# A change to a kernel

A Trainium2 kernel in Tile. Each change is traced through the code before it is run; then its result is given, and at the end why.

## The kernel

This version passes the check below. Parts that the changes do not touch are left out, as marked.

~~~python
from contextlib import ExitStack, contextmanager
import concourse.bass as bass
import concourse.tile as tile
from concourse import mybir
from concourse._compat import with_exitstack
from concourse.masks import make_identity
F32 = mybir.dt.float32
BF16 = mybir.dt.bfloat16
AF = mybir.ActivationFunctionType
ALU = mybir.AluOpType
AX = mybir.AxisListType
PSUM = bass.MemoryType.PSUM
P = 128
MASKED = -1.0e30
LN_EPS = 1e-5
class PartPool:
    pool = None
    def tile(self, *args, **kw):
        return self.pool.tile(*args, **kw)
PLACE = {
    "ist": -760, "inr": -1190, "inn": -370, "ina": -1429, "sh": -500, "sd": -790, "sp": -410,
    "sa": -690, "qk0": -320, "sq0": -480, "cs0": -570, "ad0": -190, "qk1": -240, "sq1": -390,
# ... lines 23 to 31 left out
    def __init__(self, banks):
        self.banks, self.tile, self.users = banks, None, []
    def __getitem__(self, at):
        return self.tile[at]
class Banks:
    def __init__(self, n, make):
        self.held, self.make = [None] * n, make
# ... lines 39 to 51 left out
class Step:
    def __init__(self, kind, engine, cost, rank, trace, needs, slots, after):
        self.kind, self.engine, self.cost, self.rank = kind, engine, cost, rank
        self.trace, self.needs, self.slots, self.after = trace, needs, slots, after
        self.start = self.end = self.then = None
class Plan:
    SIGNAL = 0.2
    AHEAD = 110
    WHILE = 0.0
    def __init__(self, tc, nc):
        self.tc, self.nc = tc, nc
        self.steps, self.wrote, self.read = [], {}, {}
        self.last = {}
# ... lines 65 to 100 left out
    def trace(self, s):
# ... lines 102 to 109 left out
        for ins in list(block)[n:]:
            prev = self.last.get(ins.engine)
            if prev is not None:
                self.tc.add_manual_dep(
# ... lines 114 to 121 left out
        todo = sorted(self.steps, key=lambda s: s.rank)
# ... lines 123 to 166 left out
):
    nc = tc.nc
    B, T, C = x.shape
    NB = T // P
    L = wqkv.shape[0]
    INNER = wo.shape[1]
    DH = q_scale.shape[1]
    H = INNER // DH
    HID = w2.shape[1]
    NHC = (HID + P - 1) // P
    hsz = [min(P, HID - c * P) for c in range(NHC)]
    WIN = 64
    QL = w_dq.shape[0]
    KVL = w_uk.shape[1]
    MH = 16
    MD = C // MH
    MSCALE = float(MD) ** -0.5
    const = ctx.enter_context(tc.tile_pool(name="const", bufs=1))
    sm = ctx.enter_context(tc.tile_pool(name="sm", bufs=2))
    wk, lw, lp, lc = (PartPool() for _ in range(4))
    psum = {}
    @contextmanager
    def part(work, **bufs):
        with ExitStack() as stack:
            for k, n in bufs.items():
                psum[k] = stack.enter_context(
                    tc.tile_pool(name=f"ps_{k}", bufs=n, space=PSUM)
                )
            for name, pool, n in work:
                pool.pool = stack.enter_context(tc.tile_pool(name=name, bufs=n))
            yield
    WORK_F = [("wk", wk, 1)]
    WORK_L = [("lw", lw, 2), ("lp", lp, 12), ("lc", lc, 1)]
    def tr_bank(name):
        return psum["tr"].tile([P, 512], F32, tag="tr", name=name)
    def mm_bank(name):
        return psum["mm"].tile([P, 512], F32, tag="mm", name=name)
    def pair_banks(name):
        return psum["s"].tile([P, 2, 512], F32, tag="sc", name=name)
    X = const.tile([P, B, NB, C], F32, name="X")
    Y = const.tile([P, B, NB, C], F32, name="Y")
    for b in range(B):
        nc.sync.dma_start(out=X[:, b], in_=x[b].rearrange("(n p) c -> p n c", p=P))
    def load(shape, src, name, eng):
        t = const.tile(shape, F32, name=name)
        eng.dma_start(out=t, in_=src)
        return t
    setup = ExitStack()
    rot_sb = setup.enter_context(tc.tile_pool(name="setup", bufs=1)).tile(
# ... lines 216 to 218 left out
    qk_sc = const.tile([P, L, 2, DH], F32, name="qk_sc")
# ... lines 220 to 224 left out
    for l in range(L):
# ... lines 226 to 232 left out
        t = const.tile([P, NHC, C], F32, name=f"w2{l}")
# ... lines 234 to 244 left out
    NCOL = 2 * NHC + 2
    def b1_col(l, half, c):
        k = l * NCOL + half * NHC + c
        return cols_sb[: hsz[c], k : k + 1]
    def ln_col(l, k):
        k = l * NCOL + 2 * NHC + k
        return cols_sb[:, k : k + 1]
    ident = const.tile([P, P], F32, name="ident")
    make_identity(nc, ident)
    ident16 = const.tile([P, P], BF16, name="ident16")
    nc.gpsimd.tensor_copy(ident16, ident)
    bands = []
    for first in (True, False):
        band = const.tile([P, 4, P], BF16, name=f"band{int(first)}")
        nc.gpsimd.memset(band, 0.0)
        for half in (0, WIN):
# ... lines 261 to 269 left out
        if first:
            nc.gpsimd.memset(band[:, :, :WIN], MASKED)
        bands.append(band)
    tabs = []
    HD = DH // 2
    for l in range(L):
        t = const.tile([P, 4, NB, DH], F32, name=f"tab{l}")
        for s in range(2):
            g = qk_sc[:, l, s]
            nc.vector.tensor_mul(
                t[:, 2 * s], rot_sb[:, 2 * s], g.unsqueeze(1).to_broadcast([P, NB, DH])
            )
            for lo, fr in ((0, HD), (HD, 0)):
                nc.vector.tensor_mul(
                    t[:, 2 * s + 1, :, lo : lo + HD],
                    rot_sb[:, 2 * s + 1, :, lo : lo + HD],
                    g[:, fr : fr + HD].unsqueeze(1).to_broadcast([P, NB, HD]),
                )
        tabs.append(t)
    setup.close()
    tables = []
    def load_exponentials():
        tables[:] = [
            tc.keep_in_program_order(
                nc.scalar.preload_act_table_set("natural_log_exp_and_others")
            ).ins
        ]
    def exponentials():
        return tc.issue_after(tables[0])
    load_exponentials()
    def inverse_root(x, shape, name):
        y = sm.tile(shape, F32, tag=f"ir{shape[1]}", name=f"ir_{name}")
        t = sm.tile(shape, F32, tag=f"irt{shape[1]}", name=f"irt_{name}")
        with exponentials():
            nc.scalar.activation(y, x, AF.Ln)
            nc.scalar.activation(y, y, AF.Exp, scale=-0.5)
        nc.vector.scalar_tensor_tensor(t, y, -0.5, y, ALU.mult, ALU.mult)
        nc.vector.tensor_mul(t, t, x)
        nc.vector.scalar_tensor_tensor(y, t, 1.5, y, ALU.add, ALU.mult)
        return y
    def ln_stats(src, name, late=False):
        st = sm.tile([P, NB, 6], F32, tag="st", name=f"st_{name}")
        mv = sm.tile([P, NB, 2], F32, tag="mv", name=f"mv_{name}")
        rs = sm.tile([P, NB], F32, tag="rs", name=f"rs_{name}")
        for i in range(NB):
            stats = nc.vector.bn_stats(st[:, i], src[:, i])
            if late:
                tc.keep_in_program_order(stats)
            nc.vector.bn_aggr(mv[:, i], st[:, i])
        nc.vector.tensor_scalar(rs, mv[:, :, 1], LN_EPS, None, ALU.add)
        return mv, inverse_root(rs, [P, NB], name)
    def ln_apply(dst, src, name, late=False):
        mv, rs = ln_stats(src, name, late)
        for i in range(NB):
            nc.vector.tensor_scalar(
                dst[:, i], src[:, i], mv[:, i, 0:1], rs[:, i : i + 1], ALU.subtract, ALU.mult
            )
    def transpose_blocks(src, name):
        tp = tr_bank(f"tp_{name}")
        for i in range(NB):
            nc.tensor.transpose(tp[:, i * P : (i + 1) * P], src[:, i], ident)
        return tp
    def ffn(tagname, last):
        plan = Plan(tc, nc)
        def step(kind, engine, cost, at, *args, **kw):
            return plan.step(kind, engine, cost, 100 * at + PLACE[kind], *args, **kw)
        PE, ACT, DVE, POOL, SP = range(5)
        def ring(bufs, pool, shape, tag):
            count = [0]
            def make(k):
                count[0] += 1
                return pool.tile(
                    shape, F32, tag=f"{tag}{k}", name=f"{tag}_{tagname}_{count[0]}"
                )
            return Banks(bufs, make)
# ... lines 345 to 354 left out
        r_qT = ring(2, wk, [P, INNER // P, P], "qT")
        r_pr = ring(3, wk, [P, H, P], "pr")
        r_pT = ring(4, wk, [P, 4, P], "pT")
        r_oT = ring(2, wk, [P, INNER // P, P], "oT")
# ... lines 359 to 374 left out
        def root(x, y, t):
            def first():
                nc.scalar.activation(y.tile, x.tile, AF.Ln)
                nc.scalar.activation(y.tile, y.tile, AF.Exp, scale=-0.5)
            def newton():
                nc.gpsimd.tensor_mul(t.tile, y.tile, y.tile)
                nc.gpsimd.tensor_mul(t.tile, t.tile, x.tile)
                nc.gpsimd.tensor_scalar(t.tile, t.tile, -0.5, 1.5, ALU.mult, ALU.add)
                nc.gpsimd.tensor_mul(y.tile, y.tile, t.tile)
            return first, newton
        def norm(k, w, src, dst, reads, writes, slots):
            st, mv, rs, ns, nt = (Slot(r) for r in (r_st, r_mv, r_rs, r_ns, r_nt))
            def stats():
                for i in range(NB):
                    nc.vector.bn_stats(st[:, i], src()[:, i])
                    nc.vector.bn_aggr(mv[:, i], st[:, i])
                nc.vector.tensor_scalar(rs.tile, mv[:, :, 1], LN_EPS, None, ALU.add)
            first, newton = root(rs, ns, nt)
            def apply():
                for i in range(NB):
                    nc.vector.tensor_scalar(
                        dst()[:, i], src()[:, i], mv[:, i, 0:1], ns[:, i : i + 1],
                        ALU.subtract, ALU.mult,
                    )
# ... lines 399 to 402 left out
        def transposes(src, dst):
            for i in range(NB):
                nc.tensor.transpose(dst[:, i * P : (i + 1) * P], src(i), ident)
        seqs = {}
        def shift(l, b, k):
# ... lines 408 to 410 left out
            tp, hT = Slot(mm), Slot(r_hT)
            half = C // 2
            step("sh", PE, 0.5, k, lambda: transposes(lambda i: Y[:, b, i], tp), y, [tp], [tp], 0.1)
            step(
                "sd", DVE, 0.62, k, lambda: nc.vector.tensor_copy(hT[:half, :], tp[:half, :]),
                [tp], [hT], [tp, hT], 0.1,
            )
            step("sp", POOL, 0.1, k, lambda: nc.gpsimd.memset(hT[half:, 0:1], 0.0), [], [hT], [hT])
            step(
                "sa", ACT, 0.5, k, lambda: nc.scalar.copy(hT[half:, 1:T], tp[half:, 0 : T - 1]),
                [tp], [hT], [tp, hT], 0.1,
            )
            seqs[l, b] = hT, Slot(r_kT), Slot(r_V2), Slot(r_V)
        blk = {}
        def begin(l, b, i, k):
            hT, kT, V2, V = seqs[l, b]
            sq, qk = Slot(r_sq), Slot(r_qk)
            x, y, t, q8 = (Slot(r) for r in (r_sums, r_root, r_half, r_q8))
            def project(ps, at):
                nc.tensor.matmul(
                    ps.tile, lhsT=hT[:, i * P : (i + 1) * P],
                    rhs=wqkv_sb[l][:, at * INNER : (at + 1) * INNER], start=True, stop=True,
                )
            for s in range(2):
                ps, c1, s1 = Slot(mm), Slot(r_c), Slot(r_s)
                def turned(s=s, ps=ps, c1=c1, s1=s1):
                    psv = ps.tile.rearrange("p (h d) -> p h d", d=DH)
                    nc.vector.tensor_mul(
                        c1.tile, psv, tabs[l][:, 2 * s, i].unsqueeze(1).to_broadcast([P, H, DH])
                    )
                    nc.vector.tensor_mul(
                        s1.tile.rearrange("p h (t d) -> p h t d", t=2),
                        psv.rearrange("p h (t d) -> p h t d", t=2)[:, :, ::-1],
                        tabs[l][:, 2 * s + 1, i].rearrange("p (t d) -> p t d", t=2)
                        .unsqueeze(1).to_broadcast([P, H, 2, HD]),
                    )
                step(f"qk{s}", PE, 0.91, k, lambda s=s, ps=ps: project(ps, s), [hT], [ps], [ps, hT], 0.1)
                step(
                    f"sq{s}", ACT, 0.5, k,
# ... lines 450 to 453 left out
                step(
                    f"ad{s}", POOL, 1.28, k,
                    lambda s=s, c1=c1, s1=s1: nc.gpsimd.tensor_add(
                        qk[:, s].rearrange("p (h d) -> p h d", d=DH), c1.tile, s1.tile
                    ),
                    [c1], [(qk, s)], [c1, s1, qk],
                )
            ps = Slot(mm)
            step("v", PE, 0.95, k, lambda: project(ps, 2), [hT], [ps], [ps, hT], 0.1)
            step(
                "vc", ACT, 0.5, k, lambda: nc.scalar.copy(V[:, i], ps.tile),
# ... lines 465 to 476 left out
            def sums():
                nc.vector.tensor_reduce(
                    x.tile, sq.tile.rearrange("p s (h d) -> p (s h) d", d=DH), AX.X, ALU.add
                )
                nc.vector.tensor_scalar(x.tile, x.tile, 1e-24, None, ALU.max)
# ... lines 482 to 485 left out
            def scale_k():
                kv = qk[:, 1].rearrange("p (h d) -> p h d", d=DH)
                nc.gpsimd.tensor_mul(
                    kv, kv, y[:, H:].unsqueeze(2).to_broadcast([P, H, DH])
                )
            step(
                "km", POOL, 1.05, k, scale_k, [(y, 1), (qk, 1)], [(qk, 2)], [y, qk],
            )
            step(
                "q8", POOL, 0.25, k,
                lambda: nc.gpsimd.tensor_scalar(q8.tile, y[:, :H], 8.0, None, ALU.mult),
                [(y, 1)], [q8], [y, q8],
            )
            blk[l, b, i] = qk, q8
        def turn(l, b, i, k):
# ... lines 501 to 503 left out
            for s in range(2):
                tp = Slot(mm)
                step(
                    f"tq{s}", PE, 0.5, k,
                    lambda s=s, tp=tp: transposes(
                        lambda pr: qk[:, s, pr * P : (pr + 1) * P], tp
                    ),
                    [(qk, 2 * s)], [tp], [qk, tp], 0.1,
                )
                d, key = (kT, (kT, i)) if s else (qT, qT)
                step(
                    f"tc{s}", ACT, 0.5, k,
                    lambda s=s, tp=tp: nc.scalar.copy(
                        kT[:, :, i * P : (i + 1) * P] if s else qT.tile,
                        tp.tile.rearrange("p (r t) -> p r t", t=P),
                    ),
# ... lines 520 to 522 left out
        def scores(l, b, i, k):
            qT, q8 = blk[l, b, i]
            kT = seqs[l, b][1]
            sc, pr = Slot(pairs), Slot(r_pr)
            nm, sums, inv = Slot(r_max), Slot(r_sum), Slot(r_inv)
            def products():
                sv = sc.tile.rearrange("p r (u w) -> p r u w", w=P)
                quarters = [
                    (r, w, slice(r * DH, (r + 1) * DH), slice(w * WIN, (w + 1) * WIN))
                    for r in range(2) for w in range(2)
                ]
                for r, w, rows, cols_ in quarters:
                    nc.tensor.matmul(
                        sv[cols_, r], lhsT=ident16[rows, rows],
                        rhs=bands[1 if i + w else 0][rows],
                        start=True, stop=False, skip_group_check=True,
                    )
                for u in range(H // 2):
                    for r, w, rows, cols_ in quarters:
                        k0 = i * P + (w - 1) * WIN
                        cut = WIN if k0 < 0 else 0
                        nc.tensor.matmul(
                            sv[cols_, r, u, cut:],
                            lhsT=qT[rows, u, cols_],
                            rhs=kT[rows, u, k0 + cut : k0 + P],
                            start=False, stop=(u == H // 2 - 1), skip_group_check=True,
                        )
            def maxima():
                sv = sc.tile.rearrange("p r (u w) -> p r u w", w=P)
                nc.vector.tensor_reduce(nm.tile, sv, AX.X, ALU.max, negate=True)
                nc.vector.tensor_mul(
                    nm.tile, nm.tile, q8.tile.rearrange("p (u r) -> p r u", r=2)
                )
            def exponential(g):
                sv = sc.tile.rearrange("p r (u w) -> p r u w", w=P)
                for h in range(g * H // 2, (g + 1) * H // 2):
                    nc.scalar.activation(
                        pr[:, h], sv[:, h % 2, h // 2], AF.Exp,
                        bias=nm[:, h % 2, h // 2 : h // 2 + 1], scale=q8[:, h : h + 1],
                        accum_out=sums[:, h : h + 1],
                    )
            def divide(g):
                heads = slice(g * H // 2, (g + 1) * H // 2)
                nc.gpsimd.tensor_mul(
                    pr[:, heads], pr[:, heads],
                    inv[:, heads].unsqueeze(2).to_broadcast([P, H // 2, P]),
                )
            keys = [(kT, i)] + ([(kT, i - 1)] if i else [])
            step("sc", PE, 1.35, k, products, [qT] + keys, [sc], [qT, kT, sc], 0.1)
            step("mx", DVE, 1.35, k, maxima, [sc, q8], [nm], [sc, q8, nm], 0.0)
            for g in range(2):
                heads = slice(g * H // 2, (g + 1) * H // 2)
                step(
                    f"ex{g}", ACT, 1.77, k, lambda g=g: exponential(g), [sc, nm, q8],
                    [(pr, g)], [sc, nm, q8, pr, sums], 0.1,
                )
                step(
                    f"rc{g}", DVE, 0.17, k,
                    lambda heads=heads: nc.vector.reciprocal(inv[:, heads], sums[:, heads]),
                    [(pr, g)], [(inv, g)], [sums, inv],
                )
                step(
                    f"dv{g}", POOL, 1.05, k, lambda g=g: divide(g), [(inv, g), (pr, g)],
                    [(pr, g + 2)], [inv, pr],
                )
            blk[l, b, i] = pr
        def turn_probabilities(l, b, i, k):
            pr = blk[l, b, i]
            res = []
            for g in range(2):
                tp, pT = Slot(mm), Slot(r_pT)
                step(
                    f"pt{g}", PE, 0.5, k,
                    lambda g=g, tp=tp: transposes(lambda e: pr[:, 4 * g + e], tp),
                    [(pr, g + 2)], [tp], [pr, tp], 0.1,
                )
                step(
                    f"pc{g}", ACT if g else DVE, 0.5 if g else 0.62, k,
                    lambda g=g, tp=tp, pT=pT: (nc.scalar.copy if g else nc.vector.tensor_copy)(
                        pT.tile.rearrange("p e t -> p (e t)"), tp.tile
                    ),
                    [tp], [pT], [tp, pT], 0.1,
                )
                res.append(pT)
            blk[l, b, i] = res
        def values(l, b, i, k):
            pTs = blk[l, b, i]
            _, _, V2, V = seqs[l, b]
            o, oT = Slot(mm), Slot(r_oT)
            def products():
                for u in range(H // 2):
                    for w in range(2):
                        keys = slice(WIN, P) if i + w == 0 else slice(0, P)
                        for r in range(2):
                            h = 2 * u + r
                            nc.tensor.matmul(
                                o[r * DH : (r + 1) * DH,
                                  u * P + w * WIN : u * P + (w + 1) * WIN],
                                lhsT=(V2, V)[w][keys, i, h * DH : (h + 1) * DH],
                                rhs=pTs[h // 4][keys, h % 4, w * WIN : (w + 1) * WIN],
                                start=True, stop=True, skip_group_check=True,
                            )
            step(
                "o", PE, 1.4, k, products, pTs + [(V, i), (V2, i)], [o], [o, V, V2] + pTs, 0.1
            )
            step(
                "oc", ACT, 0.5, k,
                lambda: nc.scalar.copy(oT.tile.rearrange("p r t -> p (r t)"), o.tile),
                [o], [oT], [o, oT], 0.1,
            )
            blk[l, b, i] = oT
        def residual(l, b, i, k):
            oT = blk[l, b, i]
            pw = Slot(mm)
            def products():
                for pr in range(INNER // P):
                    nc.tensor.matmul(
                        pw[:, :C], lhsT=oT[:, pr], rhs=wo_sb[l][:, pr],
                        start=(pr == 0), stop=(pr == INNER // P - 1),
                    )
            step("wo", PE, 0.98, k, products, [oT], [pw], [oT, pw], 0.1)
            step(
                "ya", DVE, 0.27, k,
# ... lines 646 to 648 left out
        def feed_forward(l, b, k):
            y = [("Y", b, i) for i in range(NB)]
            half = C // 2
            hs, fT, u = Slot(r_hs), Slot(r_fT), Slot(r_u)
            def near():
                nc.gpsimd.tensor_copy(hs[:, :, :half], Y[:, b, :, :half])
                nc.gpsimd.memset(hs[0:1, 0, half:], 0.0)
            step("hs", POOL, 0.6, k, near, y, [(hs, 0)], [hs])
            for part, rows in ((1, slice(0, 112)), (4, slice(112, P - 1))):
                step(
                    "hd", SP, 0.75, k,
                    lambda rows=rows: nc.sync.dma_start(
                        out=hs[rows.start + 1 : rows.stop + 1, :, half:],
                        in_=Y[rows, b, :, half:],
                    ),
                    y, [(hs, part)], [hs], 1.8,
                )
            step(
                "he", SP, 0.75, k,
                lambda: nc.sync.dma_start(
                    out=hs[0:1, 1:NB, half:], in_=Y[P - 1 : P, b, 0 : NB - 1, half:]
                ),
                y, [(hs, 2)], [hs], 1.8,
# ... lines 672 to 675 left out
            step(
                "b2", POOL, 1.3, k,
                lambda: nc.gpsimd.tensor_add(
                    Y[:, b], Y[:, b], b2_sb[l].unsqueeze(1).to_broadcast([P, NB, C])
                ),
                y, y, [],
# ... lines 682 to 695 left out
            def gate(ps, at, c):
                nc.tensor.matmul(
                    ps[: hsz[c], :], lhsT=w1_sb[l][:, at + c * P : at + c * P + hsz[c]],
                    rhs=fT.tile, start=True, stop=True,
                )
            def gelu(c):
                tc.keep_in_program_order(nc.scalar.activation(
                    ges[c][: hsz[c]], gates[c][: hsz[c], :], AF.Gelu, bias=b1_col(l, 1, c)
                ))
                if c == NHC - 1:
                    load_exponentials()
# ... lines 707 to 712 left out
            for c in range(NHC):
                s = step(
                    "ge", ACT, 0.6 if 0 < c < NHC - 1 else 1.9, k, lambda c=c: gelu(c),
                    gates, [ges[c]], [gates[c], ges[c]], 0.1, [front] if front else (),
                )
                if front is not None:
                    front.then = s
                front = s
# ... lines 721 to 732 left out
            def out_products():
                for i in range(NB):
                    for c in range(NHC):
                        nc.tensor.matmul(
                            po[:, i * C : (i + 1) * C],
                            lhsT=u[: hsz[c], c, i * P : (i + 1) * P],
                            rhs=w2_sb[l][: hsz[c], c],
                            start=(c == 0), stop=(c == NHC - 1),
                        )
            step("po", PE, 2.78, k, out_products, [u], [po], [u, po], 0.1)
            res = Slot(r_hs) if l == L - 1 and last else None
            def update():
                nc.vector.tensor_add(
                    Y[:, b], Y[:, b], po.tile.rearrange("p (n c) -> p n c", c=C)
                )
            step("y2", DVE, 0.65, k, update, [po] + y, y, [po])
            if l == L - 1:
                step(
                    "fi", DVE, 0.65, k,
                    lambda: nc.vector.scalar_tensor_tensor(
                        res.tile if last else X[:, b], Y[:, b], 0.5, X[:, b], ALU.mult, ALU.add
                    ),
                    y, [res if last else ("X", b)], [res] if last else [],
                )
                if last:
# ... lines 758 to 776 left out
    def unit_bank(name):
        return psum["s"].tile([P, 512], F32, tag="sc", name=name)
    def latent_weights():
        pa = unit_bank("pa_lat")
        nc.tensor.matmul(pa[:QL, :KVL], lhsT=wuq_sb, rhs=wuk_sb, start=True, stop=True)
        a = const.tile([QL, KVL], F32, name="a_lat")
        nc.vector.tensor_copy(a, pa[:QL, :KVL])
        pk = unit_bank("pk_lat")
        nc.tensor.matmul(pk[:KVL, :C], lhsT=a, rhs=wdq_sb, start=True, stop=True)
        keff = const.tile([KVL, C], F32, name="keff")
        nc.vector.tensor_copy(keff, pk[:KVL, :C])
        pv = unit_bank("pv_lat")
        nc.tensor.matmul(pv[:KVL, :C], lhsT=wuv_sb, rhs=woT_sb, start=True, stop=True)
        veff = const.tile([KVL, C], F32, name="veff")
        nc.vector.tensor_copy(veff, pv[:KVL, :C])
        full = []
        for name, lhsT, rhs in (
            ("wq", wdq_sb, wuqT_sb), ("wk", wdkv_sb, keff), ("wv", wdkv_sb, veff)
        ):
            ps = unit_bank(f"ps_{name}")
            nc.tensor.matmul(ps[:C, :C], lhsT=lhsT, rhs=rhs, start=True, stop=True)
            w = const.tile([C, C], F32, name=f"full_{name}")
            nc.vector.tensor_copy(w, ps[:C, :C])
            full.append(w)
        return full
    def in_order(ins):
        return tc.keep_in_program_order(ins)
    NSETS = 3
    def heads_of(b):
        return q_heads[b % NSETS], k_heads[b % NSETS], v_heads[b % NSETS]
    def latent_project_steps(b, full, no_shift):
        wq, wk_, wv = full
        qp, kp, vp = heads_of(b)
        xT = lw.tile([P, T], F32, tag="hT", name=f"xT_{b}")
        def norm():
            xn = lw.tile([P, NB, C], F32, tag="c1", name=f"xn_{b}")
            ln_apply(xn, X[:, b], f"lat_{b}")
            return xn
        def turn(xn):
            tp = unit_bank(f"tp_lat_{b}")
            for i in range(NB):
                in_order(nc.tensor.transpose(tp[:, i * P : (i + 1) * P], xn[:, i], ident))
            nc.scalar.copy(xT, tp)
        def spread(name, w, dst, tag):
            ps = unit_bank(f"p{name}_{b}")
            in_order(nc.tensor.matmul(ps, lhsT=w, rhs=xT, start=True, stop=True))
            flat = lw.tile([P, T], F32, tag=tag, name=f"{name}l_{b}")
            nc.scalar.copy(flat, ps)
            for d in range(MD):
                nc.sync.dma_start(out=dst[d::32], in_=flat[d::MD])
            if name == "q":
                nc.sync.dma_start(out=dst[MD::32], in_=no_shift.unsqueeze(1).to_broadcast([4, 4, T]))
        def value():
            pv = unit_bank(f"pv_{b}")
            for i in range(NB):
                in_order(nc.tensor.matmul(
                    pv[:, i * C : (i + 1) * C], lhsT=xT[:, i * P : (i + 1) * P], rhs=wv,
                    start=True, stop=True,
                ))
            nc.scalar.copy(
                vp[:, :, :, 0:MD], pv.rearrange("p (n h d) -> p n h d", h=MH, d=MD)
            )
        xn = norm()
        yield
        turn(xn)
        yield
        spread("q", wq, qp, "on")
        yield
        spread("k", wk_, kp, "oT")
        yield
        value()
    def quadrant(g):
        return slice(32 * g, 32 * g + 32)
    MAXIMA = (
        [[((3, j), 0)] for j in range(4)]
        + [[((2, j), 0), ((0, j), 3 * P)] for j in range(4)]
        + [[((1, j), 0), ((1, j + 1), 2 * P)] for j in (0, 2)]
    )
    def maxima_steps(b):
        qp, kp, _ = heads_of(b)
        nm = sm.tile([P, 4, 4, NB], F32, tag="lnm", name=f"lnm_{b}")
        nb = sm.tile([P, 4, 4, NB], F32, tag="lnb", name=f"lnb_{b}")
        def unit(held, g):
            rows = quadrant(g)
            (i0, j0), _ = held[0]
            bank = unit_bank(f"sc_{b}_{i0}_{j0}_{g}")
            blocks = bank.rearrange("p (n w) -> p n w", w=P)
            diag = {3: blocks[:, 3:], 2: blocks[:, 2:], 1: blocks[:, 1::2]}[i0]
            for k in range(4):
                yield lambda k=k: nc.tensor.matmul(
                    diag[:, :, 32 * k :], lhsT=masks["rows_of"][rows, k],
                    rhs=masks["causal"][rows, k, 32 * k :].unsqueeze(1)
                    .to_broadcast([32, len(held), P - 32 * k]),
                    start=(k == 0), stop=False, skip_group_check=True,
                )
            for n, ((i, j), at) in enumerate(held):
                yield lambda i=i, j=j, at=at, n=n: nc.tensor.matmul(
                    bank[:, at : at + (i + 1) * P], lhsT=qp[rows, j, i * P : (i + 1) * P],
                    rhs=kp[rows, j, : (i + 1) * P],
                    start=False, stop=(n == len(held) - 1), skip_group_check=True,
                )
            if i0 == 2:
                nc.vector.tensor_reduce(nb[:, g, j0], blocks, AX.X, ALU.max, negate=True)
            else:
                nc.vector.tensor_reduce(
                    nm[:, g, j0 : j0 + len(held), i0],
                    bank.rearrange("p (u w) -> p u w", u=len(held)), AX.X, ALU.max, negate=True,
                )
        def finish():
            nc.vector.tensor_reduce(nm[:, :, :, 2], nb[:, :, :, 0:3], AX.X, ALU.min)
            nc.vector.tensor_copy(nm[:, :, :, 0], nb[:, :, :, 3])
            tp = unit_bank(f"tp_nm_{b}")
            in_order(nc.tensor.transpose(
                tp[: 16 * NB, :P], nm.rearrange("p g j n -> p (g j n)"), ident
            ))
            nT = lw.tile([16 * NB, P], F32, tag="lnT", name=f"lnT_{b}")
            nc.vector.tensor_copy(nT, tp[: 16 * NB, :P])
            nc.sync.dma_start(out=qp[MD::32], in_=nT)
        return [[unit(held, (g + 2) % 4) for g in range(4)] for held in MAXIMA], finish
    SUMS = [
        held
        for j in (0, 2)
        for held in (
            [((0, j), 0)],
            [((1, j), 0), ((3, j), 3 * P)],
            [((2, j), 0), ((2, j + 1), 2 * P)],
            [((0, j + 1), 0)],
            [((1, j + 1), 0), ((3, j + 1), 3 * P)],
        )
    ]
    def sum_steps(b):
        qp, kp, vp = heads_of(b)
        outs, kept = {}, []
        def unit(held, g, res):
            rows = quadrant(g)
            (c0, j0), _ = held[0]
            bank = unit_bank(f"st_{b}_{j0}_{c0}_{g}")
            blocks = bank.rearrange("p (n w) -> p n w", w=P)
            diag = {0: blocks[:, :1], 1: blocks[:, ::3], 2: blocks[:, ::2]}[c0]
            for k in range(4):
                cut = 32 * k + 32
                yield lambda k=k, cut=cut: nc.tensor.matmul(
                    diag[:, :, :cut], lhsT=masks["rows_of"][rows, k],
                    rhs=masks["causal_t"][rows, k, :cut].unsqueeze(1)
                    .to_broadcast([32, len(held), cut]),
                    start=(k == 0), stop=False, skip_group_check=True,
                )
            for n, ((c, j), at) in enumerate(held):
                yield lambda c=c, j=j, at=at, n=n: nc.tensor.matmul(
                    bank[:, at : at + T - c * P],
                    lhsT=kp[rows, j, c * P : (c + 1) * P], rhs=qp[rows, j, c * P :],
                    start=False, stop=(n == len(held) - 1), skip_group_check=True,
                )
            pr = lp.tile([P, 512], F32, tag="pl", name=f"pl_{b}_{j0}_{c0}_{g}")
            with exponentials():
                nc.scalar.activation(pr, bank, AF.Exp, scale=MSCALE)
            res[g] = pr
        def multiply(c, j, at, res):
            first = j not in outs
            if first:
                outs[j] = [psum["o"].tile([P, 512], F32, tag="o", name=f"lo_{b}_{j}"), 0]
            outs[j][1] += 1
            for g in range(4):
                in_order(nc.tensor.matmul(
                    outs[j][0][32 * g : 32 * g + 32, c * P :],
                    lhsT=vp[:, c, 4 * g + j],
                    rhs=res[g][:, at : at + T - c * P],
                    start=first, stop=(outs[j][1] == NB), skip_group_check=True,
                ))
            if outs[j][1] < NB:
                return None
            os_ = lw.tile([P, T], F32, tag="os", name=f"os_{b}_{j}")
            nc.scalar.copy(os_, outs.pop(j)[0])
            return lambda: update(j, os_)
        def values(held, res):
            todo = kept + [(c, j, at, res) for (c, j), at in held if j == held[0][0][1]]
            kept[:] = [(c, j, at, res) for (c, j), at in held if j != held[0][0][1]]
            rest = [multiply(*what) for what in todo]
            return next((r for r in rest if r is not None), None)
        def update(j, os_):
            tp = unit_bank(f"tp_o_{b}_{j}")
            for i in range(NB):
                in_order(nc.tensor.transpose(
                    tp[:, i * P : (i + 1) * P], os_[:, i * P : (i + 1) * P], ident
                ))
            tv = tp.rearrange("p (n g d) -> p n g d", g=4, d=32)
            rs = sm.tile([P, NB, 4], F32, tag="lrs", name=f"lrs_{b}_{j}")
            nc.vector.reciprocal(rs, tv[:, :, :, MD])
            on = lw.tile([P, NB, 4, MD], F32, tag="lon", name=f"lon_{b}_{j}")
            nc.vector.tensor_mul(
                on, tv[:, :, :, 0:MD], rs.unsqueeze(3).to_broadcast([P, NB, 4, MD])
            )
            xv = X[:, b].rearrange("p n (g j d) -> p n g j d", g=4, j=4)[:, :, :, j]
            nc.gpsimd.tensor_add(xv, xv, on)
        steps = []
        for held in SUMS:
            res = {}
            steps.append((
                [unit(held, g, res) for g in range(4)],
                lambda held=held, res=res: values(held, res),
            ))
        return steps
    def run_together(units):
        units = [u for u in units if u is not None]
        while units:
            for u in list(units):
                ins = next(u, None)
                if ins is None:
                    units.remove(u)
                else:
                    in_order(ins())
    q_heads, k_heads, v_heads = [], [], []
    masks = {}
    def latent_attention():
        no_shift = lc.tile([4, T], F32, tag="no_shift", name="no_shift")
        nc.vector.memset(no_shift, 0.0)
        ones = lc.tile([4, T], F32, tag="ones", name="ones")
        nc.vector.memset(ones, 1.0)
        for k in range(NSETS):
            q_heads.append(lc.tile([P, 4, T], F32, tag=f"q{k}", name=f"q_heads{k}"))
            k_heads.append(lc.tile([P, 4, T], F32, tag=f"k{k}", name=f"k_heads{k}"))
            v_heads.append(lc.tile([P, NB, MH, 32], F32, tag=f"v{k}", name=f"v_heads{k}"))
        def blank(k, e):
            e.memset(q_heads[k], 0.0)
            e.memset(k_heads[k], 0.0)
            nc.sync.dma_start(out=k_heads[k][MD::32], in_=ones.unsqueeze(1).to_broadcast([4, 4, T]))
            e.memset(v_heads[k], 0.0)
            e.memset(v_heads[k][:, :, :, MD : MD + 1], 1.0)
        blank(0, nc.vector)
        for name in ("rows_of", "causal", "causal_t"):
            masks[name] = lc.tile([P, 4, P], BF16, tag=name, name=name)
            nc.gpsimd.memset(masks[name], 0.0)
        for g in range(4):
            for name, pattern, sign, op, fill in (
                ("rows_of", [[-32, 4], [1, P]], -1, ALU.not_equal, 1.0),
                ("causal", [[32, 4], [-1, P]], 1, ALU.is_ge, MASKED),
                ("causal_t", [[-32, 4], [1, P]], -1, ALU.is_ge, MASKED),
            ):
                rows = masks[name][quadrant(g)]
                nc.gpsimd.affine_select(
                    out=rows, in_=rows, pattern=pattern, compare_op=op, fill=fill, base=0,
                    channel_multiplier=sign,
                )
        for k in range(1, NSETS):
            blank(k, nc.gpsimd)
        full = latent_weights()
        for b in range(2):
            for _ in latent_project_steps(b, full, no_shift):
                pass
        LEAD = 2
        NS = len(SUMS)
        maxima, finish = [], {}
        for b in range(B):
            steps, finish[b] = maxima_steps(b)
            maxima.append(steps)
        assert len(maxima[0]) == NS
        for step in maxima[0]:
            run_together(step[:2])
            run_together(step[2:])
        ahead = [step for steps in maxima[1:] for step in steps]
        after = []
        finish[0]()
        for _ in range(LEAD):
            step = ahead.pop(0)
            run_together(step[:2])
            run_together(step[2:])
        held = None
        projecting = None
        for b in range(B):
            for s, (units, values) in enumerate(sum_steps(b)):
                other = ahead.pop(0) if ahead else None
                if s == 0 and b + 2 < B:
                    projecting = latent_project_steps(b + 2, full, no_shift)
                for half in (0, 2):
                    if other is not None:
                        for g in (half, half + 1):
                            run_together([units[g], other[g]])
                    else:
                        run_together(units[half : half + 2])
                    if half == 0 and held is not None:
                        rest = held()
                        if rest is not None:
                            after.append(rest)
                held = values
                if s == NS - LEAD and b + 1 < B:
                    finish[b + 1]()
                if projecting is not None and next(projecting, "end") == "end":
                    projecting = None
                if projecting is None and after:
                    after.pop(0)()
                elif len(after) > 1:
                    after.pop(0)()
        after.append(held())
        for rest in after:
            rest()
    with part(WORK_F, s=1, mm=1):
        ffn("f0", last=False)
    with part(WORK_L, s=7, o=1):
        latent_attention()
    with part(WORK_F, s=1, mm=1):
        ffn("f1", last=True)
def _rotary(T, D, window):
    import numpy as np
    half = np.arange(0, D, 2, dtype=np.float32)
    inv = (np.float32(1.0) / np.float32(10000.0) ** (half / np.float32(D))).astype(np.float32)
    t = np.arange(T, dtype=np.float32)
    fr = t[:, None] * inv[None, :]
    base = (half + np.float32(0.4 * D)) / np.float32(1.4 * D)
    power = (t - np.float32(T // 2)) / np.float32(window // 2)
    sc = base[None, :].astype(np.float64) ** power[:, None].astype(np.float64)
    cos, sin = np.cos(fr.astype(np.float64)), np.sin(fr.astype(np.float64))
    tab = np.stack(
        [
            np.concatenate([cos, cos], -1) * np.concatenate([sc, sc], -1),
            np.concatenate([-sin, sin], -1) * np.concatenate([sc, sc], -1),
            np.concatenate([cos, cos], -1) / np.concatenate([sc, sc], -1),
            np.concatenate([-sin, sin], -1) / np.concatenate([sc, sc], -1),
        ]
    ).astype(np.float32)
    return np.ascontiguousarray(tab.reshape(4, T // 128, 128, D).transpose(2, 0, 1, 3))
def _columns(ln_g, ln_b, b1):
    import numpy as np
    cols = []
    for l in range(b1.shape[0]):
        hid = b1.shape[1] // 2
        for half in range(2):
            v = b1[l, half * hid : (half + 1) * hid]
            for c in range(0, hid, 128):
                col = np.zeros(128, b1.dtype)
                col[: min(128, hid - c)] = v[c : c + 128]
                cols.append(col)
        cols += [ln_g[l], ln_b[l]]
    return np.ascontiguousarray(np.stack(cols, axis=1))
def kernel(**inputs):
    import numpy as _np
    import concourse.bacc as _bacc
    import concourse.tile as _tile
# ... lines 1114 to 1135 left out
    }
    nc = _bacc.Bacc("TRN2", target_bir_lowering=False, num_devices=1)
    arrays, args = {}, []
    for name, v in laid.items():
        v = _np.ascontiguousarray(v)
        arrays[f"in_{name}_dram"] = v
        args.append(
            nc.dram_tensor(
# ... lines 1144 to 1146 left out
    args.append(nc.dram_tensor("out_0_dram", x.shape, F32, kind="ExternalOutput").ap())
# ... lines 1148 to 1152 left out
~~~

## The check

Each version is built for the chip and then run in the instruction-level simulator with its race detector on. The run must end, and the outputs must be finite and agree with the reference within bounds. A version can fail by a data race, a semaphore race, a deadlock, NaN or inf, wrong values, a read of memory that it has not written, or a refusal by the build. The simulator fills memory that was never written with NaN and refuses most reads of bytes that still belong to an earlier tile. Tile gives a tile its slot at its first write; tiles of one tag take their slots in the order in which the code first writes them, while other ready work may be reordered; a deadlock over slots is found when the kernel is built. The race detector takes semaphore waits and drains, with what follows from them, as order. Queue order serves between TensorE's matmuls and transposes, except in the row-tile case below; on another engine it does not order a compute instruction's write after an earlier compute instruction's read, whatever the distance. It also counts as data races, when nothing orders them, two engines on one PSUM bank and 32-partition quadrant, reads included; two matmuls from different row tiles of one tiling mode into one bank and quadrant; and two Pool instructions in which different Q7 cores both read or both write the same 16 partitions, the cores being counted from each operand's start partition. A wait on an engine's compute instruction covers its earlier compute instructions. Most reads of SBUF or PSUM bytes last written under another tensor's name are refused, padding included.

## Change 1, to the kernel above

~~~diff
--- before.py
+++ after.py
@@ -911,25 +911,21 @@
             rows = quadrant(g)
             (c0, j0), _ = held[0]
             bank = unit_bank(f"st_{b}_{j0}_{c0}_{g}")
-            blocks = bank.rearrange("p (n w) -> p n w", w=P)
-            diag = {0: blocks[:, :1], 1: blocks[:, ::3], 2: blocks[:, ::2]}[c0]
-            for k in range(4):
-                cut = 32 * k + 32
-                yield lambda k=k, cut=cut: nc.tensor.matmul(
-                    diag[:, :, :cut], lhsT=masks["rows_of"][rows, k],
-                    rhs=masks["causal_t"][rows, k, :cut].unsqueeze(1)
-                    .to_broadcast([32, len(held), cut]),
-                    start=(k == 0), stop=False, skip_group_check=True,
-                )
             for n, ((c, j), at) in enumerate(held):
                 yield lambda c=c, j=j, at=at, n=n: nc.tensor.matmul(
                     bank[:, at : at + T - c * P],
                     lhsT=kp[rows, j, c * P : (c + 1) * P], rhs=qp[rows, j, c * P :],
-                    start=False, stop=(n == len(held) - 1), skip_group_check=True,
+                    start=(n == 0), stop=(n == len(held) - 1), skip_group_check=True,
                 )
             pr = lp.tile([P, 512], F32, tag="pl", name=f"pl_{b}_{j0}_{c0}_{g}")
             with exponentials():
                 nc.scalar.activation(pr, bank, AF.Exp, scale=MSCALE)
+            blocks = pr.rearrange("p (n w) -> p n w", w=P)
+            diag = {0: blocks[:, :1], 1: blocks[:, ::3], 2: blocks[:, ::2]}[c0]
+            nc.gpsimd.affine_select(
+                out=diag, in_=diag, pattern=[[0, len(held)], [1, P]], compare_op=ALU.is_ge,
+                fill=0.0, base=0, channel_multiplier=-1,
+            )
             res[g] = pr
         def multiply(c, j, at, res):
             first = j not in outs
@@ -951,8 +947,7 @@
         def values(held, res):
             todo = kept + [(c, j, at, res) for (c, j), at in held if j == held[0][0][1]]
             kept[:] = [(c, j, at, res) for (c, j), at in held if j != held[0][0][1]]
-            rest = [multiply(*what) for what in todo]
-            return next((r for r in rest if r is not None), None)
+            return [lambda what=what: multiply(*what) for what in todo]
         def update(j, os_):
             tp = unit_bank(f"tp_o_{b}_{j}")
             for i in range(NB):
@@ -977,7 +972,7 @@
             ))
         return steps
     def run_together(units):
-        units = [u for u in units if u is not None]
+        units = list(units)
         while units:
             for u in list(units):
                 ins = next(u, None)
@@ -1003,14 +998,13 @@
             e.memset(v_heads[k], 0.0)
             e.memset(v_heads[k][:, :, :, MD : MD + 1], 1.0)
         blank(0, nc.vector)
-        for name in ("rows_of", "causal", "causal_t"):
+        for name in ("rows_of", "causal"):
             masks[name] = lc.tile([P, 4, P], BF16, tag=name, name=name)
             nc.gpsimd.memset(masks[name], 0.0)
         for g in range(4):
             for name, pattern, sign, op, fill in (
                 ("rows_of", [[-32, 4], [1, P]], -1, ALU.not_equal, 1.0),
                 ("causal", [[32, 4], [-1, P]], 1, ALU.is_ge, MASKED),
-                ("causal_t", [[-32, 4], [1, P]], -1, ALU.is_ge, MASKED),
             ):
                 rows = masks[name][quadrant(g)]
                 nc.gpsimd.affine_select(
@@ -1031,44 +1025,54 @@
             maxima.append(steps)
         assert len(maxima[0]) == NS
         for step in maxima[0]:
-            run_together(step[:2])
-            run_together(step[2:])
+            run_together(step)
         ahead = [step for steps in maxima[1:] for step in steps]
-        after = []
         finish[0]()
         for _ in range(LEAD):
             step = ahead.pop(0)
-            run_together(step[:2])
-            run_together(step[2:])
+            run_together(step)
         held = None
-        projecting = None
+        waiting = []
         for b in range(B):
+            project = None
+            if b + 2 < B:
+                project = latent_project_steps(b + 2, full, no_shift)
+                next(project)
+            other_work = {1: "project", 2: "project", 4: "project", 6: "project"}
             for s, (units, values) in enumerate(sum_steps(b)):
                 other = ahead.pop(0) if ahead else None
-                if s == 0 and b + 2 < B:
-                    projecting = latent_project_steps(b + 2, full, no_shift)
-                for half in (0, 2):
+                halves = (0, 2) if other is not None else (0,)
+                due = len(waiting)
+                rest = []
+                for half in halves:
                     if other is not None:
-                        for g in (half, half + 1):
-                            run_together([units[g], other[g]])
+                        run_together([
+                            u for g in (half, half + 1) for u in (units[g], other[g])
+                        ])
                     else:
-                        run_together(units[half : half + 2])
+                        run_together(units)
                     if half == 0 and held is not None:
-                        rest = held()
-                        if rest is not None:
-                            after.append(rest)
+                        products = held()
+                        busy = other_work.get(s) or due or other is None
+                        while products and (busy or len(products) > 1):
+                            if (r := products.pop(0)()) is not None:
+                                waiting.append(r)
+                        rest = products
                 held = values
+                for r in rest:
+                    if (r := r()) is not None:
+                        waiting.append(r)
                 if s == NS - LEAD and b + 1 < B:
                     finish[b + 1]()
-                if projecting is not None and next(projecting, "end") == "end":
-                    projecting = None
-                if projecting is None and after:
-                    after.pop(0)()
-                elif len(after) > 1:
-                    after.pop(0)()
-        after.append(held())
-        for rest in after:
-            rest()
+                if project is not None and other_work.get(s):
+                    next(project, None)
+                elif due:
+                    waiting.pop(0)()
+        for product in held():
+            if (r := product()) is not None:
+                waiting.append(r)
+        for update in waiting:
+            update()
     with part(WORK_F, s=1, mm=1):
         ffn("f0", last=False)
     with part(WORK_L, s=7, o=1):
~~~

### Trace

1. Hunks in diff order.
 - `unit` in `sum_steps`: the four mask matmuls go, the score matmul gets `start=(n == 0)`, and a Pool `affine_select` is added on `pr` (tag "pl", 12 slots).
 - `values`: returns a list of lambdas instead of running the products.
 - `run_together`: loses the None filter.
 - Masks: "causal_t" goes.
 - Driver: maxima run four units at once; `project`, `other_work`, `halves`, `due`, `rest` and `waiting` replace `projecting` and `after`. PSUM tags "sc" (7 banks) and "o" (1 bank) and SBUF tags "os" and "hT" (2 slots each) are touched.

2. Does every bank column still get a first write? For `[((0, j), 0)]` the matmul covers 0:512. For `((1, j), 0), ((3, j), 3 * P)` the widths are 384 and 128, so 0:384 and 384:512. For (2, j) they are 256 and 256. The n=0 matmul has first_mm, and the Trainium skill's PSUM page says it clears the bits of the whole bank over the written quadrants; the n=1 matmul then finds clear bits at its own columns and overwrites. The sets are disjoint and fill 512 columns, so `nc.scalar.activation(pr, bank, ...)` reads only fresh data.

3. Does the selection keep the right triangle? `bank` has keys on partitions (lhsT is `kp`) and queries along the free axis from c*P, so the diagonal block is the first 128 columns at each `at`. The test value is -p + w, kept when it is >= 0: query >= key. The removed mask had -32k + w - p with fill MASKED where negative, the same triangle. Block choice: c0=0 gives block 0; c0=1 gives `::3`, blocks 0 and 3, matching at=0 and 384; c0=2 gives `::2`, blocks 0 and 2, matching 0 and 256. `pattern=[[0, len(held)], [1, P]]` has the shape of `diag`. The denominator comes from the ones column `MD : MD + 1` of vp in the same product, so it sees the zeros too.

4. Can the unmasked future scores hurt? Row MD of qp holds the negative maximum of the causal scores only, so a future entry can give an exponent above 0. `MSCALE` is MD to the power -0.5 and x is layer-normed; an overflow needs a scaled excess above about 88. Even then fill 0.0 replaces the element by selection, not multiplication. This is a residual input-dependent risk; nothing in the lines points to such sizes.

5. Is the new operand legal and ordered? `pr` is SBUF F32, so Pool may touch it; in and out are the same region and start at partition 0, so each core keeps its own partitions. ACT writes pr, Pool rewrites diag, PE reads `res[g][:, at : at + T - c * P]`: three accesses to a Tile tile, traced in that order, for which Tile generates the waits. The neighbouring Pool `tensor_add(xv, xv, on)` also starts at partition 0, on other tiles.

6. Do the 12 "pl" slots suffice with products deferred? Each step makes 4. Step 2 keeps (2, 1) in `kept`; step 3's `values` returns [(2,1) with res2, (0,1) with res3], and these run in s=4. At s=4 steps 2, 3 and 4 are live: 12 tiles. With `other` present the list has two entries: at least the first runs after half 0, the second at the latest after half 2, both before s=5 writes. With `other` None all four units of s=4 precede the products: still 12. At s=3, res1 went in s=2 (both products, `busy` by project or the trailing `for r in rest`). No thirteenth tile is needed before a release.

7. PSUM banks with four interleaved units: `units[0], other[0], units[1], other[1]` open 4 of 7 "sc" banks; finished units are read by ACT or DVE and released. Row quadrants are 0, 2, 1, 3, each unit in its own bank, so no two row tiles share one while it is live. On reuse, a matmul waits for the earlier reader, which waited for the earlier matmul. `run_together(step)` for the maxima also opens 4 with rows 2, 3, 0, 1. Single-generator ends at the same bodies as earlier, and no list contains None.

8. The "o" bank, one slot. j=0: (0,0) runs in s=1, (1,0),(3,0) in s=2, (2,0) in s=3; the count reaches 4 and `nc.scalar.copy(os_, ...)` follows. j=1 begins in s=4 with (2,1), start=True on columns 256:512, then (0,1) start=False over 0:512: adds where the bit is set and overwrites 0:256, where it was cleared. Then (1,1),(3,1) in s=5. List order preserves (2,1) as first, and `first` is evaluated when the lambda runs. At the batch edge, step 9's two products run in s=0 of the next b, before that b opens "o" in s=1.

9. Can three "os" tiles pend on two slots? With a project: j0's copy at s=3, j1's at s=5, j2's at s=8, j3's at the next s=0. Pops need `due` and no project work: s=5 pops j0, s=7 j1, s=9 j2. j3 waits through s=1 and s=2 and is popped at s=3, after j0's copy: two live. At s=5, j0 and j1 are live, then j0 goes. Without a project a pop comes one step after. The maximum is two, so this does not deadlock.

10. Does the projection finish in time, and overwrite nothing in use? `next(project)` does norm; s=1 turn, s=2 q, s=4 k, s=6 value: five advances for the five segments. Set (b+2)%3 is that of b-1; the last products reading it are traced in s=0 of b, including the deferred one, before s=2 writes qp. Maxima of b+2 start at s=8 (two lead steps plus s=0..7 consume the ten of b+1), after s=6. `finish[b + 1]` at s=8 follows its tenth step at s=7.

11. End of loop: `ahead` is empty for the last 12 steps, so `halves` is (0,) and all four units run there. After the loop `held()` completes j=3 with (1,3),(3,3), count 4, and `waiting` is drained, so every X update is emitted. "causal_t" has no remaining printed user; the maxima's "rows_of" and "causal" stay.

12. Weighing: no step found a fault. The riskiest new access is Pool's in-place selection on `pr` between exp and the products, closed by `res[g] = pr` standing after it, so products are traced later on the same tile. The residuals are overflow of unmasked exponentials and builder limits on `affine_select` with a zero step. The forecast is that it passes.

Verdict before the run: it passes the check (chance of passing: 85 in 100).

### Result

The version produced NaN or inf.

~~~text
NonfiniteError: dt.float32@st_2_1_0_2_12216_set:[[512, 128], [1, 512]]_acted has 1 nonfinite elements, 0.00152587890625%
~~~

## Trying a fix

The name `st_2_1_0_2` reads b=2, j0=1, c0=0, g=2: the unit of `[((0, j + 1), 0)]` with j=0. One of its 128 by 512 elements, 0.0015 percent, is nonfinite after `nc.scalar.activation(pr, bank, AF.Exp, scale=MSCALE)`. Row `MD` of qp carries the negated maximum over causal keys only. The change removed the MASKED matmuls, so a future key with a much larger score reaches `AF.Exp` with a positive exponent; past about 88 it overflows. The later fill 0.0 comes too late, and step 4 wrongly left this as an unlikely residual. A repair must bound future scores before the exponential. Only the `diag` blocks hold them. A minimum at 64 there leaves causal scores, at most about 0, unchanged and keeps the new selection.

~~~diff
--- before.py
+++ after.py
@@ -918,9 +918,11 @@
                     start=(n == 0), stop=(n == len(held) - 1), skip_group_check=True,
                 )
+            which = {0: slice(None, 1), 1: slice(None, None, 3), 2: slice(None, None, 2)}[c0]
+            capped = bank.rearrange("p (n w) -> p n w", w=P)[:, which]
+            nc.vector.tensor_scalar(capped, capped, 64.0, None, ALU.min)
             pr = lp.tile([P, 512], F32, tag="pl", name=f"pl_{b}_{j0}_{c0}_{g}")
             with exponentials():
                 nc.scalar.activation(pr, bank, AF.Exp, scale=MSCALE)
-            blocks = pr.rearrange("p (n w) -> p n w", w=P)
-            diag = {0: blocks[:, :1], 1: blocks[:, ::3], 2: blocks[:, ::2]}[c0]
+            diag = pr.rearrange("p (n w) -> p n w", w=P)[:, which]
             nc.gpsimd.affine_select(
                 out=diag, in_=diag, pattern=[[0, len(held)], [1, P]], compare_op=ALU.is_ge,
~~~

`MSCALE` is at most 1, so a capped score gives at most exp(64), about 6e27, finite in F32; `affine_select` then replaces it by 0.0. The cap is a Vector write to F32 PSUM between the matmuls and the activation on the same tile, so Tile orders all three. No tile or slot is added, but each bank is held through one more instruction. Remaining risks are a scheduling fault in the new driver that the overflow hid, and small differences in values. Chance of passing: 87 in 100.

The patched version passed the check.

The run confirms that bounding the `diag` blocks before `AF.Exp` cures the fault, and that the new driver passes with it; the patched version was not run on a chip. The in-place selection and the deferred products stay. It adds to every unit a Vector pass over the `diag` blocks in PSUM, which the activation must wait for. That 64.0 in particular is needed is not shown, since no other bound was tried. The message names neither the column nor the kind of the nonfinite element; that a cap on the `diag` blocks alone cures it places the element there.

## Why change 1 failed

The deciding rule is the check's: outputs must be finite, and NaN or inf fails a version. The message shows that an intermediate result counts, even one that a later instruction is meant to replace.

Before the change the `masks["causal_t"]` matmuls protected these lines: they added `MASKED` to every future score in PSUM, so its exponential was 0.

Harm on a chip is unclear, because the selection is asked to discard the element.

The trace in hindsight. Step 4 reached the spot and closed it wrongly. "Even then fill 0.0 replaces the element by selection" answers for the final value only, whereas the check fails inf on the way. "nothing in the lines points to such sizes" took the absence of a bound for safety. Layer norm bounds x, not the product with the `wq` and `wk_` weights, and no printed line bounds the excess of a future key over the causal maximum.

The printed code showed the mismatch. `maxima_steps` still adds `masks["causal"]` before its `tensor_reduce`, while the changed `unit` applies exp to every column. For query 0 the subtracted maximum is the score of one key, and the other 127 keys of that block are unbounded above. The input sizes are not printed, so the code alone shows the overflow to be possible, not certain.

Step 12 listed the overflow as a residual and should have ranked it first, above the in-place selection that it called the riskiest new access. The slot and projection counts of steps 6, 8, 9 and 10 hold on a recount.

To carry over. When a mask moves from before an exp to after it, check that the subtracted maximum covers every element that the exp now reads. If it covers only the kept ones, a later select does not stop an inf in the intermediate; bound the other elements before the exp, unless something else already keeps them small enough.
